# A change to a kernel

A Trainium2 kernel in Tile for eight cores. Each change is traced through the code before it is run; then its result is given, and at the end why.

## The inputs

From the reference program:

~~~python
kernel_name = 'mk_perceiver_d1_seqx_r2_49ff15'
~~~

The reference program's inputs, by name, type and shape, before any split over the cores:

~~~text
x: bfloat16 [1, 512, 512]
ctx_768: bfloat16 [1, 8192, 384]
L0_xattn_Wq: bfloat16 [512, 1024]
L0_xattn_Wk: bfloat16 [384, 1024]
L0_xattn_Wv: bfloat16 [384, 1024]
L0_xattn_Wo: bfloat16 [1024, 512]
L0_xattn_bo: bfloat16 [512]
L0_attn_Wq: bfloat16 [512, 512]
L0_attn_Wk: bfloat16 [512, 512]
L0_attn_Wv: bfloat16 [512, 512]
L0_attn_Wo: bfloat16 [512, 512]
L0_ffn_router_w: bfloat16 [512, 8]
L0_ffn_w_in: bfloat16 [8, 512, 512]
L0_ffn_b_in: bfloat16 [8, 512]
L0_ffn_w_out: bfloat16 [8, 512, 512]
L0_ffn_b_out: bfloat16 [8, 512]
~~~

## The kernel

This version passes the check below. Lines that stand in the diff are not repeated here, as marked.

~~~python
import math
import ml_dtypes
import numpy as np
import concourse.bass as bass
import concourse.tile as tile
from concourse import mybir
BF = mybir.dt.bfloat16
F32 = mybir.dt.float32
ACT = mybir.ActivationFunctionType
ALU = mybir.AluOpType
GROUPS = [list(range(8))]
NC = 8
EPS = 1e-5
BIG = 3.0e38
def input_shard_spec():
    ax = ("core_a", "core_b", "hbm")
    return {
        "x": (None, ax, None),
        "ctx_768": (None, ax, None),
        "L0_attn_Wq": (ax, None),
        "L0_attn_Wk": (ax, None),
        "L0_attn_Wv": (ax, None),
        "L0_attn_Wo": (ax, None),
    }
def _tables():
    bf = ml_dtypes.bfloat16
    cst = np.zeros((128, 272), np.float32)
    cst[:, 0:128] = np.eye(128)
    for r in range(8):
        for xx in range(16):
            cst[16 * r + xx, 128 + xx] = 1.0
    cst[:, 144:272] = 1.0
    inv = (1.0 / 10000.0 ** (np.arange(0, 32, 2, dtype=np.float32) / np.float32(32))).astype(np.float32)
    pos = np.arange(512, dtype=np.float32)
    fr = np.outer(pos, inv).astype(np.float32)
    cos, sin = np.cos(fr), np.sin(fr)
    rope = np.zeros((8, 128, 4, 64), np.float32)
    sc = -1.0 / math.sqrt(32.0)
    for d in range(128):
        j = d % 32
        f = j % 16
        sg = -1.0 if j < 16 else 1.0
        for r in range(8):
            p = slice(64 * r, 64 * r + 64)
            rope[r, d, 0] = cos[p, f]
            rope[r, d, 1] = sg * sin[p, f]
            rope[r, d, 2] = cos[p, f] * sc
            rope[r, d, 3] = sg * sin[p, f] * sc
    mask = np.zeros((8, 128, 4, 8, 16), np.float32)
    t, r, xx = np.meshgrid(np.arange(4), np.arange(8), np.arange(16), indexing="ij")
    tok = 64 * r + 16 * t + xx
    for c in range(8):
        for i in range(128):
            mask[c, i] = np.where(tok > 64 * c + i % 64, BIG, 0.0)
    return cst.astype(bf), rope.reshape(8, 128, 256), mask.reshape(8, 128, 512).astype(bf)
class Kernel:
    def __init__(self, tc, ins, outs):
        self.tc, self.nc, self.ins, self.outs = tc, tc.nc, ins, outs
    def load(self):
        nc, sp, ins = self.nc, self.sp, self.ins
        cst, rope, mask = _tables()
# ... lines 62 to 163 stand in the diff
            (recv,) = cc.sems
            inc = cc.remote_dma_broadcast_einops(dst, src, remote_sem=recv, **kw)
# ... lines 166 to 174 stand in the diff
                o = (4 * g + c) * 128
                nc.tensor.transpose(ps[:, o : o + 128], self.aw[:, g, 128 * c : 128 * c + 128], self.ident)
        nc.vector.tensor_copy(wt[:, 0].rearrange("p c o -> p (c o)"), ps[:, 0:512])
        nc.vector.tensor_copy(wt[:, 2].rearrange("p c o -> p (c o)"), ps[:, 512:1024])
        sv = wt[:, 0].rearrange("p c (h u j) -> p (c h) u j", u=2, j=16)
# ... lines 180 to 197 stand in the diff
        nc = self.nc
# ... lines 199 to 341 stand in the diff
        self.x2 = sp.tile([64, 512], F32, tag="xb", name="x2")
# ... lines 343 to 352 stand in the diff
        nc.vector.tensor_scalar(nm[:], top[:, 0:1], -1.0, None, ALU.mult)
        ex = sp.tile([64, 8], F32, name="ex")
        es = sp.tile([64, 1], F32, name="es")
        nc.scalar.activation(out=ex[:], in_=lg[0:64, 0:8], func=ACT.Exp, bias=nm[:], accum_out=es[:])
        mk = sp.tile([64, 8], F32, name="mk")
        nc.vector.scalar_tensor_tensor(out=mk[:], in0=lg[0:64, 0:8], scalar=top[:, 1:2], in1=ex[:], op0=ALU.is_ge, op1=ALU.mult)
        er = sp.tile([64, 1], F32, name="er")
# ... lines 360 to 391 stand in the diff
                e = 2 * b + u
# ... lines 393 to 405 stand in the diff
            self.load()
# ... lines 407 to 413 stand in the diff
def kernel(tc: tile.TileContext, ins: dict, outs: list) -> None:
    Kernel(tc, ins, outs).run()
~~~

## The check

Each version is built for the chip and then run in the instruction-level simulator with its race detector on. The run must end, and the outputs must be finite and agree with the reference within bounds. A version can fail by a data race, a semaphore race, a deadlock, NaN or inf, wrong values, a read of memory that it has not written, or a refusal by the build. The simulator fills memory that was never written with NaN and refuses most reads of bytes that still belong to an earlier tile. Tile gives a tile its slot at its first write; tiles of one tag take their slots in the order in which the code first writes them, while other ready work may be reordered; a deadlock over slots is found when the kernel is built.

## Change 1, to the kernel above

~~~diff
--- before.py
+++ after.py
@@ -62,102 +62,141 @@
         cst_d = nc.inline_tensor(cst, name="cst_tab")
         rope_d = nc.inline_tensor(rope, name="rope_tab")
         mask_d = nc.inline_tensor(mask, name="mask_tab")
-        S = nc.sync
+        S, A = nc.sync, nc.scalar
+        pid = nc.sync.partition_id()
         self.x0 = sp.tile([64, 512], BF, name="x0")
         S.dma_start(out=self.x0[:], in_=ins["x"][0])
         self.cst = sp.tile([128, 272], BF, name="cst")
-        nc.scalar.dma_start(out=self.cst[:], in_=cst_d[:, :])
+        A.dma_start(out=self.cst[:], in_=cst_d[:, :])
         self.ctx = [sp.tile([128, 4, 384], BF, tag="cx", name=f"ctx{i}", bufs=2) for i in range(2)]
         cv = ins["ctx_768"][0].rearrange("(k p) c -> p k c", p=128)
-        for i in range(2):
-            S.dma_start(out=self.ctx[i][:], in_=cv[:, 4 * i : 4 * i + 4, :])
+        wqv = ins["L0_xattn_Wq"][:, :].rearrange("(c p) n -> p c n", p=128)
+        wkv = ins["L0_xattn_Wk"][:, :].rearrange("(c p) n -> p c n", p=128)
+        wvv = ins["L0_xattn_Wv"][:, :].rearrange("(c p) n -> p c n", p=128)
         self.wq = sp.tile([128, 4, 1024], BF, tag="wq", name="wq")
-        nc.scalar.dma_start(out=self.wq[:], in_=ins["L0_xattn_Wq"][:, :].rearrange("(c p) n -> p c n", p=128))
-        self.wk = sp.tile([128, 3, 1024], BF, name="wk")
-        S.dma_start(out=self.wk[:], in_=ins["L0_xattn_Wk"][:, :].rearrange("(c p) n -> p c n", p=128))
-        self.wv = sp.tile([128, 3, 1024], BF, name="wv")
-        S.dma_start(out=self.wv[:], in_=ins["L0_xattn_Wv"][:, :].rearrange("(c p) n -> p c n", p=128))
+        self.wk = [sp.tile([128, 3, n], BF, name=f"wk{n}") for n in (256, 768)]
+        self.wv = [sp.tile([128, 3, n], BF, name=f"wv{n}") for n in (256, 768)]
+        S.dma_start(out=self.ctx[0][:], in_=cv[:, 0:4, :])
+        A.dma_start(out=self.wk[0][:], in_=wkv[:, :, 0:256])
+        S.dma_start(out=self.ctx[1][:], in_=cv[:, 4:8, :])
+        A.dma_start(out=self.wq[:, :, 0:512], in_=wqv[:, :, 0:512])
+        S.dma_start(out=self.wv[0][:], in_=wvv[:, :, 0:256])
+        A.dma_start(out=self.wq[:, :, 512:1024], in_=wqv[:, :, 512:1024])
+        S.dma_start(out=self.wk[1][:], in_=wkv[:, :, 256:1024])
+        S.dma_start(out=self.wv[1][:], in_=wvv[:, :, 256:1024])
         self.aw = sp.tile([128, 2, 512], BF, name="aw")
         for k, n in enumerate(("Wq", "Wk", "Wv", "Wo")):
             S.dma_start(out=self.aw[64 * (k % 2) : 64 * (k % 2) + 64, k // 2, :], in_=ins[f"L0_attn_{n}"][:, :])
-        self.bo = sp.tile([64, 512], BF, name="bo")
+        self.bo = sp.tile([64, 512], BF, tag="xn", name="bo")
         S.dma_start(out=self.bo[:], in_=ins["L0_xattn_bo"][:].unsqueeze(0).to_broadcast([64, 512]))
-        self.wo = sp.tile([128, 8, 512], BF, name="wo")
-        S.dma_start(out=self.wo[:], in_=ins["L0_xattn_Wo"][:, :].rearrange("(c p) n -> p c n", p=128))
-        pid = nc.sync.partition_id()
         self.rope = sp.tile([128, 4, 64], F32, name="rope")
         S.dma_start(out=self.rope[:].rearrange("p a b -> p (a b)"), in_=rope_d[bass.ds(pid, 1), :, :].rearrange("o p f -> (o p) f"))
         self.mask = sp.tile([128, 512], BF, name="mask")
         S.dma_start(out=self.mask[:], in_=mask_d[bass.ds(pid, 1), :, :].rearrange("o p f -> (o p) f"))
-        self.wr = sp.tile([128, 4, 8], BF, name="wr")
-        S.dma_start(out=self.wr[:], in_=ins["L0_ffn_router_w"][:, :].rearrange("(c p) n -> p c n", p=128))
-        self.bin = sp.tile([8, 512], BF, name="bin")
-        S.dma_start(out=self.bin[:], in_=ins["L0_ffn_b_in"][:, :])
-        self.bout = sp.tile([8, 512], BF, name="bout")
-        S.dma_start(out=self.bout[:], in_=ins["L0_ffn_b_out"][:, :])
-        self.win, self.wout = [], []
-        for e in range(8):
-            w = sp.tile([128, 4, 512], BF, name=f"win{e}")
-            S.dma_start(out=w[:], in_=ins["L0_ffn_w_in"][e].rearrange("(c p) n -> p c n", p=128))
-            self.win.append(w)
-        for e in range(8):
-            w = sp.tile([128, 4, 512], BF, name=f"wout{e}")
-            S.dma_start(out=w[:], in_=ins["L0_ffn_w_out"][e].rearrange("(c p) n -> p c n", p=128))
-            self.wout.append(w)
+        self.wrb = sp.tile([128, 4, 8], BF, name="wrb")
+        S.dma_start(out=self.wrb[:], in_=ins["L0_ffn_router_w"][:, :].rearrange("(c p) n -> p c n", p=128))
+        self.bin = sp.tile([128, 512], BF, name="bin")
+        nc.gpsimd.memset(self.bin[:], 0.0)
+        S.dma_start(out=self.bin[0:8, :], in_=ins["L0_ffn_b_in"][:, :])
+        self.bout = sp.tile([128, 512], BF, name="bout")
+        nc.gpsimd.memset(self.bout[:], 0.0)
+        S.dma_start(out=self.bout[0:8, :], in_=ins["L0_ffn_b_out"][:, :])
+        self.wo = sp.tile([128, 8, 512], BF, name="wo")
+        self.win = [sp.tile([128, 4, 512], BF, name=f"win{e}") for e in range(8)]
+        self.wout = [sp.tile([128, 4, 512], BF, name=f"wout{e}") for e in range(6)]
+        wov = ins["L0_xattn_Wo"][:, :].rearrange("(c p) n -> p c n", p=128)
+        self.bulk = [(self.wo[:, 0:4, :], wov[:, 0:4, :]), (self.wo[:, 4:8, :], wov[:, 4:8, :])]
+        self.bulk += [(self.win[e][:], ins["L0_ffn_w_in"][e].rearrange("(c p) n -> p c n", p=128)) for e in range(8)]
+        self.bulk += [(self.wout[e][:], ins["L0_ffn_w_out"][e].rearrange("(c p) n -> p c n", p=128)) for e in range(6)]
         self.ident = self.cst[:, 0:128]
         self.sel = self.cst[:, 128:144]
-        self.ones = self.cst[:, 144:272]
         self.mhalf = sp.tile([128, 1], F32, name="mhalf")
         nc.gpsimd.memset(self.mhalf[:], -0.5)
+        self.id32 = sp.tile([64, 64], F32, name="id32")
+        nc.gpsimd.tensor_copy(self.id32[:], self.cst[0:64, 0:64])
+        self.wr = sp.tile([128, 4, 8], F32, name="wr")
+        nc.gpsimd.tensor_copy(self.wr[:], self.wrb[:])
+    def late_weights(self):
+        w = self.sp.tile([128, 2, 4, 512], BF, tag="wq", name="wout67")
+        for e in (6, 7):
+            self.wout.append(w[:, e - 6])
+            self.bulk.append((w[:, e - 6], self.ins["L0_ffn_w_out"][e].rearrange("(c p) n -> p c n", p=128)))
+    def load_bulk(self, behind):
+        if not self.bulk:
+            return
+        dst, src = self.bulk.pop(0)
+        d = self.nc.sync.dma_start(out=dst, in_=src)
+        self.after(d, behind)
+    def after(self, late, early):
+        self.tc.add_manual_dep(late.ins, early.ins.name, mybir.DependencyInfo(mybir.DependencyClass.Sync, mybir.DependencyReason.DATA), reason="paced load")
+    def wcol(self, w, c, j):
+        return w[0][:, c, 128 * j : 128 * j + 128] if j < 2 else w[1][:, c, 128 * j - 256 : 128 * j - 128]
     def kvbank(self, dt=F32):
-        return self.pp.tile([128, 512 if dt is F32 else 1024], dt, tag="kv", name="kvb", bufs=2)
+        return self.pp.tile([128, 512 if dt is F32 else 1024], dt, tag="kv", name="kvb", bufs=1)
     def sbank(self):
-        return self.pp.tile([128, 2, 512], F32, tag="s", name="sb", bufs=2)
-    def obank(self, a):
-        return self.pp.tile([128, 512], F32, tag=f"o{a}", name=f"ob{a}", bufs=1)
-    def layernorm(self, src, tag):
+        return self.pp.tile([128, 2, 512], F32, tag="s", name="sb", bufs=3)
+    def obank(self):
+        return self.pp.tile([128, 512], F32, tag="o", name="ob", bufs=1)
+    def warm(self, n, cols=512):
+        if n:
+            d = self.sbank()
+            for _ in range(n):
+                self.nc.tensor.matmul(d[:, 0, 0:cols], lhsT=self.wo[:, 0, 0:128], rhs=self.wo[:, 1, 0:cols], start=True, stop=True)
+    def layernorm(self, src, tag, fp32=False, bank=None, fill=0):
         nc, sp = self.nc, self.sp
         st = sp.tile([64, 6], F32, name=f"st{tag}")
         nc.vector.bn_stats(out=st[:], in_=src)
         mv = sp.tile([64, 2], F32, name=f"mv{tag}")
         nc.vector.bn_aggr(out=mv[:], in_=st[:])
         ve = sp.tile([64, 1], F32, name=f"ve{tag}")
-        nc.gpsimd.tensor_scalar(ve[:], mv[:, 1:2], EPS, None, ALU.add)
+        nc.vector.tensor_scalar(ve[:], mv[:, 1:2], EPS, None, ALU.add)
         rs = sp.tile([64, 1], F32, name=f"rs{tag}")
         nc.gpsimd.tensor_tensor(rs[:], ve[:], self.mhalf[0:64, :], op=ALU.pow)
-        xn = sp.tile([64, 512], BF, tag="xn", name="xn")
+        dt = F32 if fp32 else BF
+        xn = sp.tile([64, 512], dt, tag="xf" if fp32 else "xn", name=f"xn{tag}")
         nc.vector.tensor_scalar(xn[:], src, mv[:, 0:1], rs[:], ALU.subtract, ALU.mult)
-        ps = self.kvbank(BF)
+        if fill:
+            self.warm(fill)
+        ps = self.kvbank(dt)
+        ident = self.id32[:] if fp32 else self.ident[0:64, 0:64]
         for c in range(4):
-            nc.tensor.transpose(ps[:, 64 * c : 64 * c + 64], xn[:, 128 * c : 128 * c + 128], self.ident[0:64, 0:64])
+            nc.tensor.transpose(ps[:, 64 * c : 64 * c + 64], xn[:, 128 * c : 128 * c + 128], ident)
         xt = sp.tile([128, 4, 64], BF, name=f"xt{tag}")
         nc.vector.tensor_copy(xt[:].rearrange("p c t -> p (c t)"), ps[:, 0:256])
-        return xt
+        if not fp32:
+            return xt
+        x32 = sp.tile([128, 4, 64], F32, name=f"x32{tag}")
+        nc.scalar.copy(x32[:].rearrange("p c t -> p (c t)"), ps[:, 0:256])
+        return xt, x32
     def front(self):
         nc, sp = self.nc, self.sp
-        xt = self.layernorm(self.x0[:], "a")
-        ps = self.kvbank()
-        for d in range(8):
-            for c in range(4):
-                nc.tensor.matmul(ps[:, 64 * d : 64 * d + 64], lhsT=self.wq[:, c, 128 * d : 128 * d + 128], rhs=xt[:, c, :], start=c == 0, stop=c == 3)
-        qm = sp.tile([128, 512], BF, name="qm")
-        nc.vector.tensor_copy(qm[:], ps[:])
-        self.qall = sp.tile([128, 8, 512], BF, name="qall")
-        self.allgather(self.qall[:], qm[:])
         self.xb = sp.tile([64, 512], F32, tag="xb", name="xb")
         nc.gpsimd.tensor_tensor(self.xb[:], self.x0[:], self.bo[:], op=ALU.add)
+        xt = self.layernorm(self.x0[:], "a")
+        self.qall = []
+        ps = self.sbank()
+        for h in range(2):
+            for d in range(4):
+                for c in range(4):
+                    nc.tensor.matmul(ps[:, h, 64 * d : 64 * d + 64], lhsT=self.wq[:, c, 512 * h + 128 * d : 512 * h + 128 * d + 128], rhs=xt[:, c, :], start=c == 0, stop=c == 3)
+            qm = sp.tile([128, 256], BF, name=f"qm{h}")
+            nc.vector.tensor_copy(qm[:], ps[:, h, 0:256])
+            qa = sp.tile([128, 8, 256], BF, name=f"qall{h}")
+            self.allgather(qa[:], qm[:])
+            self.qall.append(qa)
     def ctx_transpose(self):
         nc, sp = self.nc, self.sp
         self.ctxT = [sp.tile([128, 3, 512], BF, name=f"ctxT{i}") for i in range(2)]
         for i in range(2):
+            ps = self.sbank()[:].rearrange("p a n -> p (a n)").bitcast(BF)
             for c in range(3):
-                ps = self.kvbank(BF)
                 for k in range(4):
-                    nc.tensor.transpose(ps[:, 128 * k : 128 * k + 128], self.ctx[i][:, k, 128 * c : 128 * c + 128], self.ident)
+                    o = 512 * c + 128 * k
+                    nc.tensor.transpose(ps[:, o : o + 128], self.ctx[i][:, k, 128 * c : 128 * c + 128], self.ident)
                 if c % 2 == 0:
-                    nc.vector.tensor_copy(self.ctxT[i][:, c, :], ps[:, 0:512])
+                    nc.vector.tensor_copy(self.ctxT[i][:, c, :], ps[:, 512 * c : 512 * c + 512])
                 else:
-                    nc.scalar.copy(self.ctxT[i][:, c, :], ps[:, 0:512])
+                    nc.scalar.copy(self.ctxT[i][:, c, :], ps[:, 512 * c : 512 * c + 512])
     def exchange(self, dst, src, **kw):
         tc = self.tc
         with tc.collective(replica_groups=GROUPS, shared_outs=[dst], sems=1) as cc:
@@ -166,9 +205,9 @@
             cc.wait_inc(recv, inc, acquire=[dst])
     def allgather(self, dst, src):
         self.exchange(dst, src, repeat="R p f -> S p R f")
-    def weights_exchange(self):
+    def weights_exchange(self, cc):
         nc, sp = self.nc, self.sp
-        wt = sp.tile([128, 3, 4, 128], BF, name="wt")
+        wt = sp.tile([128, 3, 4, 128], BF, name="wtl")
         ps = self.kvbank(BF)
         for g in range(2):
             for c in range(4):
@@ -180,18 +219,16 @@
         dv = wt[:, 1].rearrange("p c (h u j) -> p (c h) u j", u=2, j=16)
         nc.gpsimd.tensor_copy(dv[:, :, 0, :], sv[:, :, 1, :])
         nc.gpsimd.tensor_copy(dv[:, :, 1, :], sv[:, :, 0, :])
-        self.wt = sp.tile([128, 3, 4, 2, 512], BF, name="wtall")
         dv = self.wt[:].rearrange("p g c w (r o) -> p (g c w) r o", r=8)
         sv = wt[:].rearrange("p g c (w o) -> p (g c w) o", w=2)
-        with self.tc.collective(replica_groups=GROUPS, shared_outs=[self.wt[:]], sems=2) as cc:
-            for h in range(2):
-                inc = cc.remote_dma_broadcast_einops(dv[:, 12 * h : 12 * h + 12], sv[:, 12 * h : 12 * h + 12], remote_sem=cc.sems[h], repeat="R p m o -> S p m R o")
-                cc.wait_inc(cc.sems[h], inc, acquire=[self.wt[:]])
+        for h in range(2):
+            inc = cc.remote_dma_broadcast_einops(dv[:, 12 * h : 12 * h + 12], sv[:, 12 * h : 12 * h + 12], remote_sem=cc.sems[8 + h], repeat="R p m o -> S p m R o")
+            cc.wait_inc(cc.sems[8 + h], inc, acquire=[self.wt[:]])
     def proj_k(self, j, i):
         nc = self.nc
         ps = self.kvbank()
         for c in range(3):
-            nc.tensor.matmul(ps[:], lhsT=self.wk[:, c, 128 * j : 128 * j + 128], rhs=self.ctxT[i][:, c, :], start=c == 0, stop=c == 2)
+            nc.tensor.matmul(ps[:], lhsT=self.wcol(self.wk, c, j), rhs=self.ctxT[i][:, c, :], start=c == 0, stop=c == 2)
         self.KT[j, i] = self.sp.tile([128, 512], BF, tag=f"KT{i}", name=f"KT{i}", bufs=2)
         nc.vector.tensor_copy(self.KT[j, i][:], ps[:])
     def proj_v(self, j, i):
@@ -199,143 +236,197 @@
         ps = self.kvbank()
         for k in range(4):
             for c in range(3):
-                nc.tensor.matmul(ps[:, 128 * k : 128 * k + 128], lhsT=self.ctxT[i][:, c, 128 * k : 128 * k + 128], rhs=self.wv[:, c, 128 * j : 128 * j + 128], start=c == 0, stop=c == 2)
+                nc.tensor.matmul(ps[:, 128 * k : 128 * k + 128], lhsT=self.ctxT[i][:, c, 128 * k : 128 * k + 128], rhs=self.wcol(self.wv, c, j), start=c == 0, stop=c == 2)
         self.V[j, i] = self.sp.tile([128, 4, 2, 65], BF, tag=f"V{i}", name=f"V{i}", bufs=2)
         nc.gpsimd.memset(self.V[j, i][:, :, :, 64:65], 1.0)
         nc.vector.tensor_copy(self.V[j, i][:, :, :, 0:64], ps[:].rearrange("p (k a d) -> p k a d", k=4, a=2))
     def alloc_kv(self):
-        nc, sp = self.nc, self.sp
+        sp = self.sp
         self.KT, self.V = {}, {}
-        self.recv = [sp.tile([128, 4, 130], BF, name=f"recv{j}") for j in range(8)]
+        self.recv = [sp.tile([128, 4, 256], BF, name=f"recv{j}") for j in range(8)]
+        self.wt = sp.tile([128, 3, 4, 2, 512], BF, tag="wt", name="wtall")
         self.OT = [sp.tile([128, 64], BF, name=f"OT{j}") for j in range(8)]
-        self.rinv = sp.tile([128, 8, 64], F32, name="rinv")
-    def scores(self, j, k):
-        nc = self.nc
+    def qk(self, u):
+        nc = self.nc
+        j, hq, kp = u // 8, (u // 4) % 2, u % 4
         s = self.sbank()
-        for a in range(2):
-            p = slice(64 * a, 64 * a + 64)
-            q = self.qall[p, :, 64 * j : 64 * j + 64].rearrange("p r (t x) -> p t r x", t=4)
-            nc.tensor.matmul(s[:, a, :], lhsT=self.KT[j, k // 4][p, 128 * (k % 4) : 128 * (k % 4) + 128], rhs=q, start=True, stop=True)
-        P = self.sp.tile([128, 2, 512], BF, tag="P", name="P", bufs=3)
-        nc.scalar.activation(out=P[:], in_=s[:], func=ACT.Exp, scale=0.125)
-        return P
-    def pv(self, j, k, P, O):
-        nc = self.nc
-        for a in range(2):
+        for i in range(2):
+            k = 2 * kp + i
+            for a in range(2):
+                p = slice(64 * a, 64 * a + 64)
+                q = self.qall[j // 4][p, :, 64 * (j % 4) + 32 * hq : 64 * (j % 4) + 32 * hq + 32].rearrange("p r (t x) -> p t r x", t=2)
+                nc.tensor.matmul(s[:, a, 256 * i : 256 * i + 256], lhsT=self.KT[j, k // 4][p, 128 * (k % 4) : 128 * (k % 4) + 128], rhs=q, start=True, stop=True)
+        P = self.sp.tile([128, 2, 512], BF, tag="P", name="P", bufs=4)
+        self.exps[u] = nc.scalar.activation(out=P[:], in_=s[:], func=ACT.Exp, scale=0.125)
+        self.P[u] = P
+    def pv(self, u, cc):
+        nc = self.nc
+        j, hq, kp = u // 8, (u // 4) % 2, u % 4
+        if kp == 0:
+            self.O = self.obank()
+        P, O = self.P.pop(u), self.O
+        for i in range(2):
+            k = 2 * kp + i
+            for a in range(2):
+                for t in range(2):
+                    o = 65 * (2 * t + a)
+                    nc.tensor.matmul(O[:, o : o + 65], lhsT=P[:, a, 256 * i + 128 * t : 256 * i + 128 * t + 128], rhs=self.V[j, k // 4][:, k % 4, a, :], start=(k == 0 and a == 0 and t == 0), stop=(k == 7), skip_group_check=True)
+        if kp == 3:
+            if hq == 0:
+                self.osb = self.sp.tile([128, 4, 4, 64], BF, tag="osb", name="osb", bufs=2)
+            osb = self.osb
+            ov = O[:, 0:260].rearrange("p (t a f) -> p t a f", t=2, a=2)
+            nc.vector.tensor_copy(osb[:, 2 * hq : 2 * hq + 2, 0:2, :], ov[:, :, :, 0:64])
+            nc.vector.tensor_copy(osb[:, 2 * hq : 2 * hq + 2, 2:4, :], ov[:, :, :, 64:65].to_broadcast([128, 2, 2, 64]))
+            if hq == 1:
+                inc = cc.remote_dma_broadcast_einops(self.recv[j][:], osb[:].rearrange("p t a f -> p t (a f)"), remote_sem=cc.sems[j], rearrange="R (S p) t f -> S (R p) t f")
+                cc.wait_inc(cc.sems[j], inc, acquire=[self.recv[j][:]])
+    def combine(self, j):
+        nc = self.nc
+        ps = self.kvbank()
+        r = self.recv[j]
+        for g in (1, 0):
             for t in range(4):
-                nc.tensor.matmul(O[a][:, 65 * t : 65 * t + 65], lhsT=P[:, a, 128 * t : 128 * t + 128], rhs=self.V[j, k // 4][:, k % 4, a, :], start=(k == 0 and t == 0), stop=(k == 7), skip_group_check=True)
-    def send_o(self, j, O, cc):
-        nc = self.nc
-        osb = self.sp.tile([128, 4, 130], BF, tag="osb", name="osb", bufs=3)
-        for a in range(2):
-            nc.vector.tensor_copy(osb[:, :, 64 * a : 64 * a + 64], O[a][:, 0:260].rearrange("p (t f) -> p t f", t=4)[:, :, 0:64])
-            nc.vector.tensor_copy(osb[:, :, 128 + a : 129 + a], O[a][:, 0:260].rearrange("p (t f) -> p t f", t=4)[:, :, 64:65])
-        inc = cc.remote_dma_broadcast_einops(self.recv[j][:], osb[:], remote_sem=cc.sems[j], rearrange="R (S p) t f -> S (R p) t f")
-        cc.wait_inc(cc.sems[j], inc, acquire=[self.recv[j][:]])
-    def combine(self, j):
-        nc = self.nc
-        ps = self.kvbank()
-        r = self.recv[j][:]
-        for t in range(4):
-            for a in range(2):
-                nc.tensor.matmul(ps[64 * a : 64 * a + 64, 64 + 16 * t : 80 + 16 * t], lhsT=r[:, t, 128 + a : 129 + a].to_broadcast([128, 64]), rhs=self.sel, start=True, stop=True)
-        for t in range(4):
-            nc.tensor.matmul(ps[:, 16 * t : 16 * t + 16], lhsT=r[:, t, 0:128], rhs=self.sel, start=True, stop=True)
-        nc.vector.reciprocal(self.rinv[:, j, :], ps[:, 64:128])
-        nc.vector.tensor_tensor(self.OT[j][:], ps[:, 0:64], self.rinv[:, j, :], op=ALU.mult)
+                nc.tensor.matmul(ps[:, 64 * g + 16 * t : 64 * g + 16 * t + 16], lhsT=r[:, t, 128 * g : 128 * g + 128], rhs=self.sel, start=True, stop=True)
+        rinv = self.sp.tile([128, 64], F32, tag="rinv", name="rinv", bufs=2)
+        if True:
+            cb = self.sp.tile([128, 128], F32, tag="comb", name="comb", bufs=2)
+            nc.vector.tensor_copy(cb[:], ps[:, 0:128])
+            nc.vector.reciprocal(rinv[:], cb[:, 64:128])
+            nc.vector.tensor_tensor(self.OT[j][:], cb[:, 0:64], rinv[:], op=ALU.mult)
     def cross(self):
         nc, tc = self.nc, self.tc
+        self.exps, self.P = {}, {}
         for i in range(2):
             self.proj_k(0, i)
+        for i in range(2):
             self.proj_v(0, i)
-        with tc.collective(replica_groups=GROUPS, shared_outs=[r[:] for r in self.recv], sems=8) as cc:
-            prev = None
-            for j in range(8):
-                O = [self.obank(a) for a in range(2)]
-                for k in range(8):
-                    P = self.scores(j, k)
-                    if prev is not None:
-                        self.pv(*prev)
-                        if prev[1] == 7:
-                            self.send_o(prev[0], prev[3], cc)
-                    prev = (j, k, P, O)
-                    if j < 7 and k in (1, 2, 3, 4):
-                        (self.proj_k if k < 3 else self.proj_v)(j + 1, (k + 1) % 2)
-                    if j > 0 and k == 6:
+        with tc.collective(replica_groups=GROUPS, shared_outs=[r[:] for r in self.recv] + [self.wt[:]], sems=10) as cc:
+            with tc.manual_schedule(engines={mybir.EngineType.PE}):
+                self.qk(0)
+                for s in range(32):
+                    j, r = s // 4, s % 4
+                    for u in (2 * s + 1, 2 * s + 2):
+                        if u < 64:
+                            self.qk(u)
+                    if r == 2 and j > 0:
                         self.combine(j - 1)
-                if j == 7:
-                    self.wops = self.kvbank()
-                    for m in range(7):
-                        self.wo_mm(m)
-            self.pv(*prev)
-            self.send_o(prev[0], prev[3], cc)
-        self.combine(7)
+                    if s > 0:
+                        self.pv(2 * s - 1, cc)
+                    if j < 7:
+                        (self.proj_k if r < 2 else self.proj_v)(j + 1, r % 2)
+                    elif r == 3:
+                        self.wops = self.kvbank()
+                        for m in range(7):
+                            self.wo_mm(m)
+                    self.pv(2 * s, cc)
+                    if s == 5:
+                        self.weights_exchange(cc)
+                    if s >= 2:
+                        self.load_bulk(self.exps[2 * s])
+                self.pv(63, cc)
+        self.combine7()
+    def combine7(self):
+        nc = self.nc
+        ps = self.obank()
+        r = self.recv[7]
+        for g in (1, 0):
+            for t in range(4):
+                nc.tensor.matmul(ps[:, 64 * g + 16 * t : 64 * g + 16 * t + 16], lhsT=r[:, t, 128 * g : 128 * g + 128], rhs=self.sel, start=True, stop=True)
+        rinv = self.sp.tile([128, 64], F32, tag="rinv", name="rinv", bufs=2)
+        nc.vector.reciprocal(rinv[:], ps[:, 64:128])
+        nc.vector.tensor_tensor(self.OT[7][:], ps[:, 0:64], rinv[:], op=ALU.mult)
         self.wo_mm(7)
         self.x1 = self.sp.tile([64, 512], F32, tag="x1", name="x1")
         nc.vector.tensor_tensor(self.x1[:], self.wops[0:64, :], self.xb[:], op=ALU.add)
     def wo_mm(self, m):
         self.nc.tensor.matmul(self.wops[0:64, :], lhsT=self.OT[m][:], rhs=self.wo[:, m, :], start=m == 0, stop=m == 7)
     def self_attn(self):
-        nc, sp = self.nc, self.sp
-        xt = self.layernorm(self.x1[:], "b")
+        nc, sp, tc = self.nc, self.sp, self.tc
+        xt = self.layernorm(self.x1[:], "b", fill=8)
         wt = self.wt
         qk = sp.tile([128, 2, 4, 64], BF, name="qk")
-        for u in (1, 0):
-            ps = self.kvbank()
+        kall = sp.tile([128, 8, 256], BF, tag="cx", name="kall", bufs=2)
+        vall = sp.tile([128, 4, 512], BF, tag="cx", name="vall", bufs=2)
+        def proj(u):
+            s = self.sbank()
+            t = sp.tile([128, 2, 4, 64], F32, tag="rt", name="rt")
             for g in range(2):
                 for d in range(4):
                     for c in range(4):
-                        nc.tensor.matmul(ps[:, 256 * g + 64 * d : 256 * g + 64 * d + 64], lhsT=wt[:, g, c, u, 128 * d : 128 * d + 128], rhs=xt[:, c, :], start=c == 0, stop=c == 3)
-            t = sp.tile([128, 2, 4, 64], F32, tag="rt", name="rt")
-            for g in range(2):
+                        nc.tensor.matmul(s[:, g, 64 * d : 64 * d + 64], lhsT=wt[:, g, c, u, 128 * d : 128 * d + 128], rhs=xt[:, c, :], start=c == 0, stop=c == 3)
                 tab = self.rope[:, (2 if u == 0 else 0) + g, :].unsqueeze(1).to_broadcast([128, 4, 64])
-                nc.vector.tensor_tensor(t[:, g], ps[:, 256 * g : 256 * g + 256].rearrange("p (c i) -> p c i", c=4), tab, op=ALU.mult)
+                nc.vector.tensor_tensor(t[:, g], s[:, g, 0:256].rearrange("p (c i) -> p c i", c=4), tab, op=ALU.mult)
             nc.vector.tensor_tensor(qk[:, u], t[:, 0], t[:, 1], op=ALU.add)
-            if u == 1:
-                kall = sp.tile([128, 8, 256], BF, tag="cx", name="kall", bufs=2)
-                self.allgather(kall[:], qk[:, 1].rearrange("p c i -> p (c i)"))
+        proj(1)
+        self.allgather(kall[:], qk[:, 1].rearrange("p c i -> p (c i)"))
         ps = self.kvbank()
         for c in range(4):
             nc.tensor.matmul(ps[0:64, :], lhsT=xt[:, c, :], rhs=wt[:, 2, c, 0, :], start=c == 0, stop=c == 3)
         vs = sp.tile([64, 512], BF, name="vs")
         nc.scalar.copy(vs[:], ps[0:64, :])
-        vall = sp.tile([128, 4, 512], BF, tag="cx", name="vall", bufs=2)
         self.exchange(vall[:], vs[:], repeat="R (t x) f -> S (R x) t f", sizes={"t": 4})
-        OT, OL = self.obank(0), self.obank(1)
-        n = 0
-        for a in range(4):
-            s = self.sbank()
+        proj(0)
+        OT = self.obank()
+        L = sp.tile([128, 8], F32, name="L")
+        S, PT = {}, {}
+        def score(a):
+            S[a] = s = self.sbank()
             p = slice(32 * a, 32 * a + 32)
             for cc in range(2):
                 for u in range(2):
                     c = 2 * cc + u
                     kk = kall[p, :, 64 * c : 64 * c + 64].rearrange("p r (t x) -> p t r x", t=4)
                     nc.tensor.matmul(s[64 * u : 64 * u + 64, cc, :], lhsT=qk[p, 0, c, :], rhs=kk, start=True, stop=True)
-            for cc in range(2):
-                m = sp.tile([128, 1], F32, tag="am", name="am", bufs=4)
-                nc.vector.tensor_tensor_reduce(out=s[:, cc, :], in0=s[:, cc, :], in1=self.mask[:], scale=1.0, scalar=BIG, op0=ALU.add, op1=ALU.min, accum_out=m[:])
-                P = sp.tile([128, 512], BF, tag="AP", name="AP", bufs=3)
-                nc.scalar.activation(out=P[:], in_=s[:, cc, :], func=ACT.Exp, scale=-1.0, bias=m[:])
-                pt = self.kvbank(BF)
+        def soft(n):
+            a, cc = n // 2, n % 2
+            s = S[a]
+            m = sp.tile([128, 1], F32, tag="am", name="am", bufs=4)
+            nc.vector.tensor_tensor_reduce(out=s[:, cc, :], in0=s[:, cc, :], in1=self.mask[:], scale=1.0, scalar=BIG, op0=ALU.add, op1=ALU.min, accum_out=m[:])
+            P = sp.tile([128, 512], BF, tag="P", name="AP", bufs=4)
+            nc.scalar.activation(out=P[:], in_=s[:, cc, :], func=ACT.Exp, scale=-1.0, bias=m[:], accum_out=L[:, n : n + 1])
+            r = sp.tile([128, 1], F32, tag="ar", name="ar", bufs=4)
+            nc.vector.reciprocal(r[:], L[:, n : n + 1])
+            P2 = sp.tile([128, 512], BF, tag="AP2", name="AP2", bufs=2)
+            nc.vector.tensor_scalar(P2[:], P[:], r[:], None, ALU.mult)
+            pt = s[:, cc, :].bitcast(BF)
+            for t in range(4):
+                nc.tensor.transpose(pt[:, 128 * t : 128 * t + 128], P2[:, 128 * t : 128 * t + 128], self.ident)
+            PT[n] = sp.tile([128, 512], BF, tag="APT", name="APT", bufs=3)
+            if n % 2:
+                nc.vector.tensor_copy(PT[n][:], pt[:, 0:512])
+            else:
+                nc.scalar.copy(PT[n][:], pt[:, 0:512])
+        def pv(n):
+            a, cc = n // 2, n % 2
+            p = slice(32 * a, 32 * a + 32)
+            for u in range(2):
+                c = 2 * cc + u
+                h = 4 * c + a
                 for t in range(4):
-                    nc.tensor.transpose(pt[:, 128 * t : 128 * t + 128], P[:, 128 * t : 128 * t + 128], self.ident)
-                PT = sp.tile([128, 4, 128], BF, tag="PT", name="PT", bufs=3)
-                if n % 2:
-                    nc.vector.tensor_copy(PT[:].rearrange("p t q -> p (t q)"), pt[:, 0:512])
-                else:
-                    nc.scalar.copy(PT[:].rearrange("p t q -> p (t q)"), pt[:, 0:512])
-                n += 1
-                for u in range(2):
-                    c = 2 * cc + u
-                    h = 4 * c + a
-                    for t in range(4):
-                        nc.tensor.matmul(OT[p, 64 * c : 64 * c + 64], lhsT=vall[:, t, 32 * h : 32 * h + 32], rhs=PT[:, t, 64 * u : 64 * u + 64], start=t == 0, stop=t == 3)
-                    for t in range(4):
-                        nc.tensor.matmul(OL[p, 64 * c : 64 * c + 64], lhsT=self.ones[:, 0:32], rhs=PT[:, t, 64 * u : 64 * u + 64], start=t == 0, stop=t == 3)
-        rl = sp.tile([128, 256], F32, name="rl")
-        nc.vector.reciprocal(rl[:], OL[:, 0:256])
+                    nc.tensor.matmul(OT[p, 64 * c : 64 * c + 64], lhsT=vall[:, t, 32 * h : 32 * h + 32], rhs=PT[n][:, 128 * t + 64 * u : 128 * t + 64 * u + 64], start=t == 0, stop=t == 3)
+        with tc.manual_schedule(engines={mybir.EngineType.PE}):
+            for a in range(3):
+                score(a)
+            soft(0)
+            soft(1)
+            score(3)
+            soft(2)
+            soft(3)
+            pv(0)
+            pv(1)
+            soft(4)
+            soft(5)
+            pv(2)
+            pv(3)
+            soft(6)
+            soft(7)
+            pv(4)
+            pv(5)
+            pv(6)
+            pv(7)
         on = sp.tile([128, 4, 64], BF, name="on")
-        nc.vector.tensor_tensor(on[:].rearrange("p c i -> p (c i)"), OT[:, 0:256], rl[:], op=ALU.mult)
+        nc.vector.tensor_copy(on[:].rearrange("p c i -> p (c i)"), OT[:, 0:256])
         ps = self.kvbank()
         for c in range(4):
             nc.tensor.matmul(ps[0:64, :], lhsT=on[:, c, :], rhs=wt[:, 2, c, 1, :], start=c == 0, stop=c == 3)
@@ -343,10 +434,13 @@
         nc.vector.tensor_tensor(self.x2[:], ps[0:64, :], self.x1[:], op=ALU.add)
     def moe(self):
         nc, sp = self.nc, self.sp
-        xt = self.layernorm(self.x2[:], "c")
+        xt, x32 = self.layernorm(self.x2[:], "c", fp32=True, fill=8)
+        H = []
+        for b in range(2):
+            H.append(self.expert_in(b, xt))
         lg = self.kvbank()
         for c in range(4):
-            nc.tensor.matmul(lg[0:64, 0:8], lhsT=xt[:, c, :], rhs=self.wr[:, c, :], start=c == 0, stop=c == 3)
+            nc.tensor.matmul(lg[0:64, 0:8], lhsT=x32[:, c, :], rhs=self.wr[:, c, :], start=c == 0, stop=c == 3)
         top = sp.tile([64, 8], F32, name="top")
         nc.vector.max(out=top[:], in_=lg[0:64, 0:8])
         nm = sp.tile([64, 1], F32, name="nm")
@@ -360,32 +454,20 @@
         nc.vector.reciprocal(er[:], es[:])
         gate = sp.tile([64, 8], BF, name="gate")
         nc.vector.tensor_scalar(gate[:], mk[:], er[:], None, ALU.mult)
-        G = self.kvbank()
+        G = self.obank()
         for e in range(8):
             nc.tensor.matmul(G[:, 64 * e : 64 * e + 64], lhsT=gate[:, e : e + 1].to_broadcast([64, 128]), rhs=self.ident[0:64, 0:64], start=True, stop=True)
         Gs = sp.tile([128, 8, 64], BF, name="Gs")
         nc.vector.tensor_copy(Gs[:].rearrange("p e i -> p (e i)"), G[:])
         gt = self.kvbank()
         nc.tensor.matmul(gt[0:8, 0:64], lhsT=gate[:], rhs=self.ident[0:64, 0:64], start=True, stop=True)
-        gts = sp.tile([8, 64], BF, name="gts")
-        nc.vector.tensor_copy(gts[:], gt[0:8, 0:64])
-        Y = self.obank(0)
-        hgs = []
-        for b in range(4):
-            H = self.sbank()
-            for u in range(2):
-                e = 2 * b + u
-                for d in range(4):
-                    o = H[:, 0, 256 * u + 64 * d : 256 * u + 64 * d + 64]
-                    nc.tensor.matmul(o, lhsT=self.bin[:, 128 * d : 128 * d + 128], rhs=self.ident[0:8, e : e + 1].to_broadcast([8, 64]), start=True, stop=False)
-                    for c in range(4):
-                        nc.tensor.matmul(o, lhsT=self.win[e][:, c, 128 * d : 128 * d + 128], rhs=xt[:, c, :], start=False, stop=c == 3)
-            hg = sp.tile([128, 2, 4, 64], BF, tag="hg", name="hg", bufs=2)
-            nc.scalar.activation(out=hg[:].rearrange("p e d i -> p (e d i)"), in_=H[:, 0, :], func=ACT.Gelu_apprx_tanh)
-            hh = sp.tile([128, 2, 4, 64], BF, name=f"hh{b}")
-            for u in range(2):
-                nc.vector.tensor_tensor(hh[:, u], hg[:, u], Gs[:, 2 * b + u, :].unsqueeze(1).to_broadcast([128, 4, 64]), op=ALU.mult)
-            hgs.append(hh)
+        gts = sp.tile([128, 64], BF, name="gts")
+        nc.gpsimd.memset(gts[:], 0.0)
+        nc.vector.tensor_copy(gts[0:8, :], gt[0:8, 0:64])
+        hgs = [self.expert_act(0, H[0], Gs), self.expert_act(1, H[1], Gs)]
+        for b in (2, 3):
+            hgs.append(self.expert_act(b, self.expert_in(b, xt), Gs))
+        Y = self.obank()
         nc.tensor.matmul(Y[0:64, :], lhsT=gts[:], rhs=self.bout[:], start=True, stop=False)
         for b in range(4):
             for u in range(2):
@@ -393,13 +475,32 @@
                 for d in range(4):
                     h = d % 2
                     nc.tensor.matmul(Y[64 * h : 64 * h + 64, :], lhsT=hgs[b][:, u, d, :], rhs=self.wout[e][:, d, :], start=(h == 1 and e == 0 and d == 1), stop=(e == 7 and d >= 2))
+        ob = sp.tile([64, 512], BF, name="ob")
         t1 = sp.tile([64, 512], F32, tag="x1", name="t1")
         nc.vector.tensor_tensor(t1[:], Y[0:64, :], self.x2[:], op=ALU.add)
-        ob = sp.tile([64, 512], BF, name="ob")
         nc.vector.tensor_tensor(ob[:], Y[64:128, :], t1[:], op=ALU.add)
-        oall = sp.tile([64, 8, 512], BF, tag="wq", name="oall")
+        oall = sp.tile([64, 8, 512], BF, tag="wt", name="oall")
         self.allgather(oall[:], ob[:])
         nc.sync.dma_start(out=self.outs[0][0].rearrange("(r p) f -> p r f", r=8), in_=oall[:])
+    def expert_in(self, b, xt):
+        nc = self.nc
+        H = self.sbank()
+        for u in range(2):
+            e = 2 * b + u
+            for d in range(4):
+                o = H[:, 0, 256 * u + 64 * d : 256 * u + 64 * d + 64]
+                nc.tensor.matmul(o, lhsT=self.bin[:, 128 * d : 128 * d + 128], rhs=self.ident[:, e : e + 1].to_broadcast([128, 64]), start=True, stop=False)
+                for c in range(4):
+                    nc.tensor.matmul(o, lhsT=self.win[e][:, c, 128 * d : 128 * d + 128], rhs=xt[:, c, :], start=False, stop=c == 3)
+        return H
+    def expert_act(self, b, H, Gs):
+        nc, sp = self.nc, self.sp
+        hg = sp.tile([128, 2, 4, 64], BF, tag="hg", name="hg", bufs=2)
+        nc.scalar.activation(out=hg[:].rearrange("p e d i -> p (e d i)"), in_=H[:, 0, :], func=ACT.Gelu_apprx_tanh)
+        hh = sp.tile([128, 2, 4, 64], BF, tag="P", name="hh", bufs=4)
+        for u in range(2):
+            nc.vector.tensor_tensor(hh[:, u], hg[:, u], Gs[:, 2 * b + u, :].unsqueeze(1).to_broadcast([128, 4, 64]), op=ALU.mult)
+        return hh
     def run(self):
         tc = self.tc
         with tc.sbuf_pool(name="sb", bufs=1) as self.sp, tc.psum_pool(name="ps", bufs=1) as self.pp:
@@ -407,7 +508,7 @@
             self.alloc_kv()
             self.front()
             self.ctx_transpose()
-            self.weights_exchange()
+            self.late_weights()
             self.cross()
             self.self_attn()
             self.moe()
~~~

### Trace

1. The hunks in order.
   - Load: two DMA queues, `wk`/`wv` split 256/768, `bo` moved to tag `xn`, `bin`/`bout` padded to 128 rows, `wo`/`win`/`wout` deferred into `self.bulk`, new `id32` and fp32 `wr`.
   - Helpers: `late_weights` on tag `wq`, `load_bulk`, `after`, `wcol`; pools `kv` 1, `s` 3, `o` 1; `warm`; an fp32 layernorm.
   - `front` gathers in two halves; `ctx_transpose` uses bitcast `s` banks.
   - `weights_exchange` joins the cross collective with semaphores 8 and 9.
   - `qk`, `pv`, `combine`, `cross`, `combine7`: 64 units under a manual PE order.
   - `self_attn`: new order, P normalised before its transpose.
   - `moe`: `expert_in`/`expert_act`, padded biases, `hh` on tag `P`, `oall` on tag `wt`.

2. PSUM: `kv` 1 bank, `s` 3×2 banks, `o` 1 bank, 8 in all. The Trainium skill gives 8 banks of 2 KiB per partition. The fit is exact.

3. SBUF. The old loop made eight tiles from one variable `w` with different names and kept all of them live at one buffer, so a tile's default tag follows its name; `wtl` and `wt` are therefore separate. Large entries in bytes per partition:
   - x0 1024, cst 544, cx 8192, wq 8192, wk+wv 12288, aw 2048, xn 1024, rope+mask 2048, bin+bout 2048: 37408.
   - wo 8192, win 32768, wout 24576, wt 24576: 127520.
   - recv 16384, OT 1024, qall 8192, qm 1024, ctxT 6144, KT 4096, V 4160 (4224 padded): 168608.
   - P 8192, osb 4096, comb+rinv 1536, id32+wr+wrb 448, xf 2048, xt 1536, x32 1024: 187488.
   - xb+x1 4096, wtl 3072, qk 1024, rt 2048, AP2 2048, APT 3072, vs 1024, on 512: 204384.
   - Gs 1024, gts 128, hg 2048, ob 1024: 208608, plus about 1 KiB of small tiles at 32 bytes each.
   
   The usable size by the Trainium skill is about 208 KiB, 212992 bytes. Some 3 KiB remain.

4. Is every deferred weight loaded before its read? `bulk` has 2+8+6 entries and `late_weights` adds 2, so 18. `if s >= 2: self.load_bulk(self.exps[2 * s])` runs 30 times. At s=2 the key is 4, and `qk(4)` was issued at s=1; at s=31 the key is 62, issued at s=30. The pops end at s=19. `wo` arrives by s=2 and 3; its first reader is `wo_mm` at s=31, and `warm` comes later, since `front` uses `fill=0`. `wout67` takes the `wq` slot (8192 bytes in both) after the projections of `front`. No reader precedes its writer.

5. `bo` on tag `xn`: could `xna` evict it unread? `self.xb` is computed before `self.layernorm(self.x0[:], "a")`, and the slot passes on only after that read. `wcol` for j=2 gives columns 0:128 of `w[1]`, for j=7 640:768. Both are inside 768.

6. Does the manual PE order of `cross` lock slots? Order: qk0, qk1, qk2, proj_k(1,0), pv0, qk3, qk4, pv1, proj_k(1,1), pv2, qk5, qk6, pv3. With three `s` slots qk3 needs exp 0 only, and qk4 exp 1. At s=2 the live `P` tiles are 3, 4, 5 and 6, exactly four, because pv2 has already been issued. At s=30, qk61 and qk62 leave 59 to 62, again four. KT of j+1 is first written at s=4j; the slot's old tile, j-1, was last read by qk(8j-1), earlier. V of j+1 comes at s=4j+2, after pv(8j-1) at s=4j. The order moves.

7. `combine(j-1)` sits at s=4j+2 and needs every core's send after pv(8j-1) at s=4j. Sends come earlier in the same order on all cores, so no ring of waits forms. `recv[j]` has its own `cc.sems[j]`, and the weights have 8 and 9, each waited on once for its own increment.

8. Bank sharing. In `qk` row tile a=0 writes bank `s[:, 0]` and a=1 writes `s[:, 1]`; the Trainium skill warns of different row tiles in one bank, and here each bank gets one row tile. In `pv` only the first matmul (k=0, a=0, t=0) has start; the other three column groups find their bits clear and overwrite, then all accumulate. The Trainium skill allows this for disjoint columns. O uses 260 columns.

9. Values of the send. `osb` holds two value blocks and two sum blocks repeated 64 times; after the scatter, `r[:, t, 128:256]` gives sums on partitions 64a..64a+63, matching the values. Query columns order as t, rank, x: 128 per t, token 16t+x. The layouts agree.

10. `wops` takes `kv` at s=31, after `combine(6)` at s=30 has been copied out. `combine7` uses `o`, freed by the copies after pv63. `warm` takes an `s` slot, and the transposes of layernorm b wait for `x1` to release `kv`. No circle.

11. Self attention: score 0 to 2 fill the three `s` slots; score(3) follows soft(0) and soft(1), which empty S[0]. `APT` has three slots: PT[3] needs pv(0), which PE reaches after the transposes of soft(3), and these do not need PT[3]. PT5 needs pv(2) and PT7 pv(4), likewise. The transposes overwrite `s[:, cc]` only after exp read it, since `P2` comes from that exp. Rows of P are queries, so the per-partition `r` is the right divisor and `OT` needs none.

12. MoE: rows 8 to 127 of `bin`, `bout` and `gts` are zeroed before rows 0:8 are written, and `ident[:, e]` selects row e. H0 and H1 hold two `s` slots, later ones rotate. `G` leaves `o` before Y. Four `hh` tiles fill four `P` slots, with every `AP` done. The fp32 transpose has fp32 input, identity and output. `oall` needs 8192 of the 24576 bytes of `wt`, last read by the output projection.

13. Could the queued bulk DMAs stall the sync queue? Each waits for an exp whose inputs precede it in program order, so the wait ends.

14. No fault follows from the printed lines. The riskiest new access is the `P`/`s` rotation under the fixed PE order, closed by pv(2s) being issued before qk(2s+3). What stays open is the thin SBUF margin and how the builder treats a manual order around remote waits. The forecast is a pass.

Verdict before the run: it passes the check (chance of passing: 72 in 100).

### Result

The version passed the check.

## Why change 1 passed

A near version deadlocked:

~~~text
concourse.bass_interp.DeadlockException: Deadlock detected!
Tile V0_838 (needed by I-839, InstMemset from kernel.py::241) is waiting for a slot of tag 'V0' (without tag= or offset=, a tile's tag is its name) of pool 'sb' (bufs=2); all of that tag's slots are held by V0_438, V0_647.
Tile V1_886 (needed by I-887, InstMemset from kernel.py::241) is waiting for a slot of tag 'V1' (without tag= or offset=, a tile's tag is its name) of pool 'sb' (bufs=2); all of that tag's slots are held by V1_486, V1_695.
[cut]
~~~

From that version to this one:

~~~diff
--- before.py
+++ after.py
@@ -208,5 +208,5 @@
     def weights_exchange(self, cc):
         nc, sp = self.nc, self.sp
-        wt = sp.tile([128, 3, 4, 128], BF, name="wt")
+        wt = sp.tile([128, 3, 4, 128], BF, name="wtl")
         ps = self.kvbank(BF)
         for g in range(2):
~~~

The place most easily broken is the tag of the local weight tile. A tile without `tag=` or `offset=` takes its name as tag, as the message states. `alloc_kv` gives the gathered weights `tag="wt", name="wtall"`, and pool `sb` has `bufs=1`. The near version named the local tile `name="wt"`, so it needed that same single slot.

The local tile is first written by the `tensor_copy` lines of `weights_exchange`, at s=5. The gathered `self.wt` is filled by the broadcast that reads the local tile, and it is already named in `shared_outs` when the collective opens. Whichever of the two holds the only slot, the other waits for it: the local tile is released only after the broadcast, which needs the slot of `self.wt`, and `self.wt` only after its reads in `self_attn`, which need the broadcast. It is a circle either way. `name="wtl"` gives the local tile a slot of its own.

The message printed names `V0` and `V1`, both slots held, not `wt`; its rest is cut. The likely link is that the local tile never got the slot: its `tensor_copy` lines could then not empty the single `kv` bank, the manually ordered PE stream stopped at the next user of that bank, `combine(0)` at s=6, and later `pv` calls never released the older V tiles. The renamed line is the only difference, so the collision is well pinned, the path to V less so. Tile found this while building; no program reached a chip.

`oall` shares `wt` too, but is written after the last reads of `wtall`.

The trace in hindsight. The forecast was right. Step 3 decided it: "`wtl` and `wt` are therefore separate", though it was used only for the space sum, and the circle was not drawn.

Step 6 stands: "At s=2 the live `P` tiles are 3, 4, 5 and 6, exactly four, because pv2 has already been issued." The loop issues qk(5), qk(6), pv(3), pv(4) at s=2, and pv(2) came at s=1; so 3 to 6 is right. Its opening order, "pv2, qk5", also agrees.

Step 4, "30 times", stands too: s=2 to 31 is 30 trips, and 18 entries end at s=19. 

The result settles the open SBUF margin and the builder's handling of the manual order.

To carry over. When a tile is given an explicit tag, compare it with the names of untagged tiles in the same pool: with one slot, a source and the destination written from it must not share a tag.
